# A change to a kernel

A Trainium2 kernel in raw Bass. Each change is traced through the code before it is run; then its result is given, and at the end why.

## The inputs

From the reference program:

~~~python
kernel_name = 'mk_flamingo_gated_d2_seqx_r4_b9f3e1'
~~~

The reference program's inputs, by name, type and shape:

~~~text
x: float32 [32, 112, 256]
ctx_512: float32 [32, 375, 128]
g_xattn: float32 [2]
g_ffn: float32 [2]
L0_xattn_Wq: float32 [256, 256]
L0_xattn_bq: float32 [256]
L0_xattn_Wk: float32 [128, 256]
L0_xattn_bk: float32 [256]
L0_xattn_Wv: float32 [128, 256]
L0_xattn_bv: float32 [256]
L0_xattn_Wo: float32 [256, 256]
L0_xattn_bo: float32 [256]
L0_ffn_wf: float32 [256, 256]
L0_ffn_uf: float32 [256, 256]
L0_ffn_bf: float32 [256]
L0_ffn_wi: float32 [256, 256]
L0_ffn_ui: float32 [256, 256]
L0_ffn_bi: float32 [256]
L0_ffn_wc: float32 [256, 256]
L0_ffn_uc: float32 [256, 256]
L0_ffn_bc: float32 [256]
L0_ffn_wo: float32 [256, 256]
L0_ffn_uo: float32 [256, 256]
L0_ffn_bo: float32 [256]
L0_ffn_in_c: float32 [256]
L1_xattn_Wq: float32 [256, 1024]
L1_xattn_Wk: float32 [128, 1024]
L1_xattn_Wv: float32 [128, 1024]
L1_xattn_Wo: float32 [1024, 256]
L1_xattn_bo: float32 [256]
L1_ffn_centroids: float32 [64, 256]
L1_ffn_expert_biases: float32 [64]
L1_ffn_Ws_up: float32 [256, 128]
L1_ffn_Ws_down: float32 [128, 256]
L1_ffn_W_up: float32 [64, 256, 128]
L1_ffn_W_down: float32 [64, 128, 256]
~~~

## The kernel

This version passes the check below. Parts that the changes do not touch are left out, as marked.

~~~python
import math
from contextlib import ExitStack
import concourse.bass as bass
from concourse import mybir
from concourse.alu_op_type import AluOpType as ALU
F32 = mybir.dt.float32
U32 = mybir.dt.uint32
I32 = mybir.dt.int32
ACT = mybir.ActivationFunctionType
AX = mybir.AxisListType.X
P = 128
LN_EPS = 1e-5
# ... lines 13 to 15 left out
BANKS = 8
# ... lines 17 to 59 left out
class Lanes:
    def __init__(self, order, n_seq):
        self.order, self.n_seq = order, n_seq
        self.lane = {name: lane for _, _, name, lane in order}
        self.n = {(lane, k): sum(x[1] == k and x[3] == lane for x in order)
                  for lane in set(self.lane.values()) for k in ("pre", "post", "own")}
    def before(self, i, name):
# ... lines 67 to 79 left out
        for _, kind, x, of in self.order:
# ... lines 81 to 84 left out
    def out(self, j, name):
        if isinstance(j, int) and j < 0:
            return 0
        kind = next(k for _, k, x, _ in self.order if x == name)
        return self.before(j + {"pre": -1, "post": 1, "own": 0}[kind], name) + 1
    def run(self, hooks, i, h, par, first=False, last=False):
        for slot, kind, name, _ in self.order:
# ... lines 92 to 113 left out
def experts_shape(t):
    NB, NQ, _ = t["x"].shape
# ... lines 116 to 119 left out
def allocate(nc, es, t):
    def sb(name, shape):
        return es.enter_context(nc.sbuf_tensor(name, shape, F32))
# ... lines 123 to 127 left out
    w = dict(
        ident=sb("ident", [P, P]),
# ... lines 130 to 139 left out
        earlier=sb("earlier", [P, P]),
# ... lines 141 to 145 left out
def allocate_a(nc, es, t):
    def sb(name, shape):
        return es.enter_context(nc.sbuf_tensor(name, shape, F32))
# ... lines 149 to 179 left out
    sp.dma_start(to.ctxn[par][:, :full, :], rows[:full * P].rearrange("(c p) d -> p c d", p=P)).then_inc(to.ctx_in[par], 16)
    sp.dma_start(to.ctxn[par][:NK - full * P, full, :], rows[full * P:]).then_inc(to.ctx_in[par], 16)
def setup(nc, t, w, bank, first):
    NB, NQ, D = t["x"].shape
    H, CC = 16, D // P
    DK0 = D // H
    E = t["L1_ffn_W_up"].shape[0]
    with ExitStack() as es:
        def sb(name, shape):
            return es.enter_context(nc.sbuf_tensor(name, shape, F32))
        def sem(name):
            return es.enter_context(nc.semaphore(name))
        cen, bo_raw, g_raw = sb("cen", [E, D]), sb("bo_raw", [P, 2, D]), sb("g_raw", [P, 4])
        CAP, _ = experts_shape(t)
        region_i = es.enter_context(nc.sbuf_tensor("region_i", [P, E], I32))
        more = sem("more_consts")
        in_c, nat = sb("in_c", [P, CC]), sb("nat", [P, len(GATE_WEIGHTS), CC, D])
        rows_i = es.enter_context(nc.sbuf_tensor("rows_i", [P, 3], I32))
        halved = sem("rows_halved")
        loaded, consts = sem("loaded"), sem("consts")
        g_ready, scaled = sem("g_ready"), sem("scaled")
        nat_in = [sem(f"nat_in{n}") for n in range(len(GATE_WEIGHTS))]
        written, evacuated, state = sem("set_written"), sem("set_evacuated"), sem("state_zeroed")
        chunked = "(c p) n -> p c n"
        column = "(c p) -> p c"
        loads = [
            (g_raw[:, 0:2], bcast(t["g_xattn"], 2)), (g_raw[:, 2:4], bcast(t["g_ffn"], 2)),
            (w["wq0"][:], t["L0_xattn_Wq"].rearrange(chunked, p=P)),
            (w["wo0"][:], t["L0_xattn_Wo"].rearrange(chunked, p=P)),
            (w["wk0"][:], t["L0_xattn_Wk"]), (w["wv0"][:], t["L0_xattn_Wv"]),
            (w["bv0"][:, 0:D], bcast(t["L0_xattn_bv"], D)), (w["bv0"][:, D:2 * D], bcast(t["L0_xattn_bv"], D)),
            (bo_raw[:, 0, :], bcast(t["L0_xattn_bo"], D)), (bo_raw[:, 1, :], bcast(t["L1_xattn_bo"], D)),
            (w["bo_ffn"][:], bcast(t["L0_ffn_bo"], D)), (w["ebias"][:], bcast(t["L1_ffn_expert_biases"], E)),
            (cen[:], t["L1_ffn_centroids"]),
        ]
        columns = [
            (w["bq0"], "L0_xattn_bq"), (w["bk0"], "L0_xattn_bk"), (w["gate_bias"][:, 0, :], "L0_ffn_bf"),
            (w["gate_bias"][:, 1, :], "L0_ffn_bi"), (w["gate_bias"][:, 2, :], "L0_ffn_bc"), (in_c, "L0_ffn_in_c"),
        ]
        n_loads = len(loads) + len(columns)
        EARLY = 6
        with nc.Block() as block:
            @block.sync
            def _(sp):
                for dst, src in loads:
                    sp.dma_start(dst, src).then_inc(loaded, 16)
                for j in range(2):
                    load_sequence(sp, t, first, j, j)
                for dst, name in columns:
                    sp.dma_start(dst[:], t[name].rearrange(column, p=P), allow_slow_non_contiguous=True).then_inc(loaded, 16)
            @block.gpsimd
            def _(pool):
                ident = w["ident"]
                nc.gpsimd.memset(ident[:], 0.0).then_inc(consts, 1)
                nc.gpsimd.memset(w["neg_half"][:], -0.5).then_inc(consts, 1)
                nc.gpsimd.memset(w["ones"][:], 1.0).then_inc(more, 1)
                nc.gpsimd.memset(w["earlier"][:], 1.0).then_inc(more, 1)
                nc.gpsimd.memset(w["chosen"][:], 0.0).then_inc(more, 1)
                nc.gpsimd.iota(region_i[:], pattern=[[CAP // 8, 64]], base=0, channel_multiplier=0).then_inc(more, 1)
                pool.wait_ge(consts, 2)
                nc.gpsimd.affine_select(out=ident[:], in_=ident[:], compare_op=ALU.not_equal, fill=1.0, base=0,
                                        pattern=[[-1, P]], channel_multiplier=1).then_inc(consts, 1)
                nc.gpsimd.iota(rows_i[:, 0:1], pattern=[[0, 1]], base=0, channel_multiplier=1).then_inc(halved, 1)
                pool.wait_ge(more, 4)
                nc.gpsimd.affine_select(out=w["earlier"][:], in_=w["earlier"][:], compare_op=ALU.is_gt, fill=0.0, base=0,
                                        pattern=[[1, P]], channel_multiplier=-1).then_inc(more, 1)
            @block.scalar
            def _(act):
                for n, name in enumerate(GATE_WEIGHTS):
                    act.dma_start(nat[:, n], t[f"L0_ffn_{name}"].rearrange(chunked, p=P)).then_inc(nat_in[n], 16)
                act.wait_ge(loaded, 16 * n_loads)
                nc.scalar.activation(w["g_tanh"][:], g_raw[:], ACT.Tanh).then_inc(g_ready, 1)
            @block.tensor
            def _(pe):
                used = [0]
                def start():
                    n = used[0]
                    used[0] += 1
                    if n >= BANKS:
                        pe.wait_ge(evacuated, n - BANKS + 1)
# ... lines 260 to 267 stand in the diff
                            mm = pe.transpose(b[:, ic * D + mc * P:ic * D + mc * P + P],
                                              nat[:, n, mc, ic * P:(ic + 1) * P], ident[:])
# ... lines 270 to 282 stand in the diff
                used = [0]
                def evacuate(dst, n):
                    b = bank[used[0] % BANKS]
                    used[0] += 1
                    dve.wait_ge(written, used[0])
                    nc.vector.tensor_copy(dst, b[:, 0:n]).then_inc(evacuated, 1)
                for name in GATE_WEIGHTS[:EARLY]:
                    evacuate(flat(w[name + "T"][:]), CC * D)
                evacuate(flat(w["cenT"][:]), CC * E)
                dve.wait_ge(g_ready, 1)
                for n in range(2):
                    nc.vector.tensor_scalar(w["tgbo"][n][:], bo_raw[:, n, :], w["g_tanh"][:, n:n + 1], None, ALU.mult).then_inc(scaled, 1)
                nc.vector.tensor_scalar(w["gate_bias"][:, 0:2, :], w["gate_bias"][:, 0:2, :], 0.5, None, ALU.mult).then_inc(scaled, 1)
                dve.wait_ge(halved, 1)
                nc.vector.tensor_scalar(rows_i[:, 1:2], rows_i[:, 0:1], 4, None, ALU.arith_shift_right).then_inc(halved, 1)
                dve.wait_ge(halved, 2)
                nc.vector.tensor_scalar(rows_i[:, 2:3], rows_i[:, 1:2], 1, None, ALU.bitwise_and).then_inc(halved, 1)
                dve.wait_ge(halved, 3)
                nc.vector.tensor_scalar(w["half"][:, 1:2], rows_i[:, 2:3], float(DK0) ** -0.5, None, ALU.mult).then_inc(halved, 1)
                dve.wait_ge(halved, 4)
                nc.vector.tensor_scalar(w["half"][:, 0:1], w["half"][:, 1:2], -1.0, float(DK0) ** -0.5, ALU.mult, ALU.add).then_inc(halved, 1)
                dve.wait_ge(halved, 5)
                for e in range(2):
                    nc.vector.tensor_scalar(w["bq0h"][:, e, :], w["bq0"][:], w["half"][:, e:e + 1], None, ALU.mult).then_inc(scaled, 1)
                dve.wait_ge(state, 1)
                for c in range(CC):
                    nc.vector.tensor_scalar(w["cT"][:, c, :], w["cT"][:, c, :], in_c[:, c:c + 1], None, ALU.add).then_inc(scaled, 1)
                dve.wait_ge(more, 5)
                nc.vector.tensor_scalar(w["region"][:], region_i[:], 8.0, 1.0, ALU.mult, ALU.add).then_inc(scaled, 1)
                for name in GATE_WEIGHTS[EARLY:]:
                    evacuate(flat(w[name + "T"][:]), CC * D)
                dve.wait_ge(scaled, 6 + CC)
def layer0_phase(nc, t, w, bank, arriving, x1pre_d, ctxT_d, rows_d):
    x, ctx = t["x"], t["ctx_512"]
    NB, NQ, D = x.shape
    NK = ctx.shape[1]
    H, CC = 16, D // P
    DK = D // H
    KEYS = key_chunks(NK)
    KC = len(KEYS)
    NT = H // 4
    NV = 2
    assert D == 2 * P and ctx.shape[2] == P and DK == 16
    uses = Lanes(ORDER_A, NB)
    s_bank, pt_bank = bank[0:4], bank[4:6]
    lane_bank = {"dve": bank[6], "act": bank[7]}
    ident, g_tanh = w["ident"], w["g_tanh"]
    LEAD = 4
    RING = 8
    PT_RING = 16
    DVE_KEEPS = (3, )
    def head(n):
        return 8 * (n // 8) + 2 * (n % 4) + n // 4 % 2
    def loads(j, par):
        return (j - par) * 8 + 16
    def kept_by_dve(n):
        return n % 4 in DVE_KEEPS
    def kept(i, n):
        if n < 0:
            i, n = i - 1, H + n
        mine = sum(kept_by_dve(m) for m in range(n))
        each = len(DVE_KEEPS) * NT
        return each * i + mine, (H - each) * i + n - mine
    def place(name):
        return [x for _, _, x, _ in uses.order].index(name)
    def later(*names):
        return max(names, key=place)
    for one, other in (("ctxT", "k0"), ("ctxT", "k1"), ("ctxT", "v01"), ("ctxT", "v2"), ("xT", "q"), ("va1", "wo"), ("wo", "lnT"),
                       ("lnT", "gate_f"), ("lnT", "gate_i"), ("lnT", "gate_g"), ("lnT", "h_in")):
        assert place(one) < place(other)
    last_post = later("gate_f", "gate_i", "gate_g", "h_in")
    with ExitStack() as es:
        def sb(name, shape):
            return es.enter_context(nc.sbuf_tensor(f"{name}_0", shape, F32))
        def sem(name):
            return es.enter_context(nc.semaphore(f"{name}_0"))
        kT = [sb(f"kT{n}", [P, CC, NK]) for n in range(2)]
        qT = [sb(f"qT{n}", [P, CC, 2, NQ]) for n in range(2)]
        ctxn, xt, x_in, ctx_in = arriving.ctxn, arriving.xt, arriving.x_in, arriving.ctx_in
        ctxT = sb("ctxT", [P, NK])
# ... lines 363 to 368 left out
        CAP, _ = experts_shape(t)
# ... lines 370 to 392 left out
        with nc.Block() as block:
            @block.sync
            def _(sp):
# ... lines 396 to 435 left out
            def _(pe):
# ... lines 437 to 446 left out
                def turn(i, n):
                    wait_kept(pe, i, n - 1)
                    pe.wait_ge(exped, H * i + n + 1)
                    for c in range(KC):
                        mm = pe.transpose(pt_bank[n % 2][:, c * NQ:(c + 1) * NQ],
                                          prob[:, n % RING, c * P:(c + 1) * P], ident[:NQ, :NQ])
# ... lines 453 to 458 left out
                def values(v):
                    def f(i, par, n):
# ... lines 461 to 463 left out
                        for g in (2 * v, 2 * v + 1):
                            for c, (_, size) in enumerate(KEYS):
# ... lines 466 to 472 left out
                def transposed(name, src, ready):
                    def f(j, par, n):
                        misc = lane(name, n)
                        pe.wait_ge(ready, j + 1)
                        for c in range(CC):
                            mm = pe.transpose(misc[:, c * NQ:(c + 1) * NQ], src[:, c * P:(c + 1) * P], ident[:NQ, :NQ])
# ... lines 479 to 488 left out
                def ctx_transposed(j, par, n):
                    misc = lane("ctxT", n)
                    pe.wait_ge(ctx_in[par], 2 * loads(j, par))
                    for c, (k, size) in enumerate(KEYS):
                        mm = pe.transpose(misc[:, k:k + size], ctxn[par][:size, c, :], ident[:size, :size])
# ... lines 494 to 509 left out
                def inverse(v):
                    def f(p, par, n):
                        misc = lane(f"r{v}", n)
                        pe.wait_ge(expanded, NV * p + v + 1)
                        left(pe.transpose(misc[:, :NQ], rexp[:, v, :], ident[:NQ, :NQ]), f"r{v}")
# ... lines 515 to 577 left out
            def _(act):
# ... lines 579 to 651 left out
            def _(dve):
# ... lines 653 to 782 left out
                for _, kind, name, _ in uses.order:
# ... lines 784 to 793 left out
            def _(pool):
# ... lines 795 to 816 left out
def layer1_phase(nc, t, w, bank, x1pre_d, ctxT_d, rows_d, x3_d, wdn, wup, table, beyond, in_wq):
# ... lines 818 to 830 left out
    s_bank, pt_bank = bank[0:4], bank[4:6]
    lane_bank = {"dve": bank[6], "act": bank[7]}
    ident, g_tanh = w["ident"], w["g_tanh"]
# ... lines 834 to 842 left out
    def place(name):
        return [x for _, _, x, _ in uses.order].index(name)
# ... lines 845 to 853 left out
    with ExitStack() as es:
        def sb(name, shape):
            return es.enter_context(nc.sbuf_tensor(f"{name}_1", shape, F32))
        def sem(name):
            return es.enter_context(nc.semaphore(f"{name}_1"))
# ... lines 859 to 891 left out
        CAP, N = experts_shape(t)
# ... lines 893 to 895 left out
        upto, picked, ahead, more = (in_wq([P, E]) for _ in range(4))
# ... lines 897 to 926 left out
        with nc.Block(no_gpsimd_drain=True) as block:
            @block.sync
            def _(sp):
# ... lines 930 to 970 left out
            def _(pe):
# ... lines 972 to 979 left out
                def turn(i, n):
                    wait_kept(pe, i, n - 1)
                    pe.wait_ge(exped, H * i + n + 1)
                    for c in range(KC):
                        mm = pe.transpose(pt_bank[n % 2][:, c * NQ:(c + 1) * NQ],
                                          prob[:, n % RING, c * P:(c + 1) * P], ident[:NQ, :NQ])
# ... lines 986 to 994 left out
                def values(g):
                    def f(i, par, n):
# ... lines 997 to 999 left out
                        for a in range(2):
                            for c, (_, size) in enumerate(KEYS):
                                for b in range(2):
                                    m = 4 * g + 2 * a + b
                                    mm = pe.matmul(out[DK * b:DK * b + DK, a * NQ:(a + 1) * NQ], vals[:size, c, DK * m:DK * m + DK],
                                                   pT[:size, m % PT_RING, c * NQ:(c + 1) * NQ], start=(c == 0), stop=(c == KC - 1))
                        left(mm, f"va{g}")
                    return f
                def transposed(name, src, ready):
                    def f(j, par, n):
                        misc = lane(name, n)
                        pe.wait_ge(ready, j + 1)
                        for c in range(CC):
                            mm = pe.transpose(misc[:, c * NQ:(c + 1) * NQ], src[:, c * P:(c + 1) * P], ident[:NQ, :NQ])
                        left(mm, name)
                    return f
                def q(g):
                    def f(j, par, n):
                        misc = lane(f"q{g}", n)
                        other_lane(f"q{g}", j, "xT")
                        for a in range(4):
                            p = 4 * g + a
                            for c in range(CC):
                                mm = pe.matmul(misc[:, a * NQ:(a + 1) * NQ], w["wq1"][:, c, p * P:(p + 1) * P], xT[:, c, :],
                                               start=(c == 0), stop=(c == CC - 1))
                        left(mm, f"q{g}")
                    return f
                def k(p):
                    def f(j, par, n):
                        misc = lane(f"k{p}", n)
                        pe.wait_ge(ctx_in[par], loads(j, par))
                        mm = pe.matmul(misc[:, :NK], w["wk1"][:, p * P:(p + 1) * P], ctxT[par][:], start=True, stop=True)
                        left(mm, f"k{p}")
                    return f
                def v(half, c):
                    def f(j, par, n):
                        misc = lane(f"v{half}{c}", n)
                        pe.wait_ge(ctx_in[par], loads(j, par))
                        k, size = KEYS[c]
                        mm = pe.matmul(misc[:size, :HALF], ctxT[par][:, k:k + size],
                                       w["wv1"][:, half * HALF:(half + 1) * HALF], start=True, stop=True)
                        left(mm, f"v{half}{c}")
                    return f
                def inverse(g):
                    def f(p, par, n):
                        misc = lane(f"r{g}", n)
                        pe.wait_ge(expanded, NT * p + g + 1)
                        for a in range(2):
                            mm = pe.transpose(misc[:, a * NQ:(a + 1) * NQ], rexp[:, g % 2, a * P:(a + 1) * P], ident[:NQ, :NQ])
                        left(mm, f"r{g}")
                    return f
                def wo(p, par, n):
                    misc = lane("wo", n)
                    for c in range(PAIRS):
                        mm = pe.matmul(misc[:NQ, :D], oT[par][:, c, :], w["wo1"][:, c, :], start=(c == 0), stop=(c == PAIRS - 1))
                    left(mm, "wo")
                def router(p, par, n):
                    misc = lane("router", n)
                    for c in range(CC):
                        mm = pe.matmul(misc[:NQ, :E], x1T[:, c, :], w["cenT"][:, c, :], start=(c == 0), stop=(c == CC - 1))
                    left(mm, "router")
                def rank(p, par, n):
                    misc = lane("rank", n)
                    pe.wait_ge(routed, N_ROUTER * p + 5)
                    wait(pe, placed, N_PLACED * p)
                    pe.matmul(misc[:NQ, :E], w["earlier"][:NQ, :NQ], rt[:, 4, :], start=True, stop=False)
                    mm = pe.matmul(misc[:NQ, :E], w["ones"][:NQ, :NQ], w["chosen"][:], start=False, stop=True)
                    left(mm, "rank")
                def shared_up(p, par, n):
                    misc = lane("shared_up", n)
                    other_lane("shared_up", p, "lnT")
                    for c in range(CC):
                        mm = pe.matmul(misc[:, :NQ], w["sup"][:, c, :], x1T[:, c, :], start=(c == 0), stop=(c == CC - 1))
                    left(mm, "shared_up")
                def shared_down(p, par, n):
                    misc = lane("shared_down", n)
                    pe.wait_ge(shared, 3 * (p + 1))
                    mm = pe.matmul(misc[:NQ, :D], hs[:], w["sdn"][:], start=True, stop=True)
                    left(mm, "shared_down")
                hooks = {"xT": transposed("xT", xln, x_normed), "wo": wo, "lnT": transposed("lnT", x1ln, y_normed),
                         "router": router, "rank": rank, "shared_up": shared_up, "shared_down": shared_down}
# ... lines 1081 to 1086 stand in the diff
                def next_scores(i, par, g, last):
                    if g + 1 < NT:
                        scores(i, par, g + 1)
                    elif not last:
                        scores(i + 1, 1 - par, 0)
                def body(i, par, first, last):
                    for g in range(NT):
                        n = 4 * g
                        uses.run(hooks, i, n, par, first, last)
                        next_scores(i, par, g, last)
                        uses.run(hooks, i, n + 1, par, first, last)
                        turn(i, n)
                        turn(i, n + 1)
                        uses.run(hooks, i, n + 2, par, first, last)
                        turn(i, n + 2)
                        turn(i, n + 3)
                        uses.run(hooks, i, n + 3, par, first, last)
                for i in range(NB):
                    body(i, i % 2, i == 0, i == NB - 1)
                def count():
                    pe.wait_ge(exped, H * NB)
                    pe.matmul(bank[0][:, :E], w["ones"][:NQ, :], w["chosen"][:], start=True, stop=False)
                    pe.matmul(bank[0][:, :E], w["ones"][:NQ, :], rt[:, 4, :], start=False, stop=True).then_inc(counted, 1)
                rank_alone = hooks["rank"]
                def rank_and_count(p, par, n):
                    rank_alone(p, par, n)
                    count()
                shared_down_alone = hooks["shared_down"]
                def table_and_shared_down(p, par, n):
                    pe.wait_ge(made, N_TABLE)
                    for column, of in enumerate((0, 2)):
                        for c in range(CH):
                            mm = pe.transpose(bank[2 + column][0:1, c * P:(c + 1) * P], found[:, of, c:c + 1], ident[:])
                        mm.then_inc(table_turned, 1)
                    shared_down_alone(p, par, n)
                hooks["rank"] = rank_and_count
                hooks["shared_down"] = table_and_shared_down
                uses.run(hooks, NB, None, 0, last=True)
                for c in range(CH):
                    pe.wait_ge(made, N_MADE - CH + c + 1)
                    mm = pe.matmul(bank[1][:, c * P:(c + 1) * P], w["ones"][:], overlaps[:, c * P:(c + 1) * P], start=True, stop=True)
                mm.then_inc(spread, 1)
                pe.wait_ge(table_kept, 2)
                pe.wait_ge(weighted, NB)
                for _ in range(36):
                    pe.transpose(bank[0][:, :P], ident[:], ident[:])
            def full(eng, lane, n):
                eng.wait_ge(lane_full[lane], n + 1)
                return lane_bank[lane]
            def valued(eng, i, g):
                wait(eng, lane_full["dve"], uses.out(i, f"va{g}"))
            def room_in_pT(eng, i, n):
                g = n // 4 - PT_RING // 4
                valued(eng, i if g >= 0 else i - 1, g % NT)
            def room_in_vals(eng, j, half):
                valued(eng, j - 1, 2 * half + 1)
            @block.scalar
            def _(act):
                def exponentials(i, par, n):
                    r = n % 4
                    act.wait_ge(maxed, H * i + n + 1)
                    if n == 0:
                        wait(act, inverted, NT * (i - 1))
                    wait(act, turned, H * i + n + 1 - RING)
                    nc.scalar.activation(prob[:, n % RING, :NK], s_bank[r][:NQ, :NK], ACT.Exp, bias=nmax[:, r:r + 1],
                                         accum_out=rsum[:, par, n:n + 1]).then_inc(exped, 1)
                def keep_turned(i, n):
                    act.wait_ge(turned, H * i + n + 1)
                    room_in_pT(act, i, n)
                    nc.scalar.copy(pT[:, n % PT_RING, :], pt_bank[n % 2][:, :KC * NQ]).then_inc(kept_act, 1)
                def q(g):
                    def f(j, par, n):
                        misc = full(act, "act", n)
                        wait(act, scored, H * (j - 1))
                        nc.scalar.activation(flat(qT[par][:, 4 * g:4 * g + 4, :]), misc[:, :4 * NQ], ACT.Copy,
                                             scale=float(DK) ** -0.5).then_inc(lane_free["act"], 1)
                    return f
                def k(p):
                    def f(j, par, n):
                        misc = full(act, "act", n)
# ... lines 1167 to 1236 left out
            def _(dve):
# ... lines 1238 to 1397 left out
                for _, part in parts_x:
# ... lines 1399 to 1439 left out
                def tile_counts():
# ... lines 1441 to 1444 left out
                    step(nc.vector.tensor_scalar(tiles_i[:, 0, :], bank[0][:, :E], float(P - 1), None, ALU.add))
                    step(nc.vector.tensor_scalar(final[:, :E], bank[0][:, :E], -float(P), 0.0, ALU.add, ALU.max))
# ... lines 1447 to 1462 left out
                def keep_table():
                    to = table.rearrange("o (n k) -> o n k", k=2)
                    for column in range(2):
                        dve.wait_ge(table_turned, column + 1)
                        nc.vector.tensor_copy(to[:, :, column], bank[2 + column][0:1, :CH * P]).then_inc(table_kept, 1)
                def overlapped():
                    step(nc.vector.tensor_tensor(found[:, 3, :], found[:, 3, :], found[:, 2, :], ALU.subtract))
                    for c in range(CH):
                        step(nc.vector.tensor_scalar(overlaps[:, c * P:(c + 1) * P], ident[:], found[:, 3, c:c + 1], None, ALU.mult))
                    assert done[0] == N_MADE
                    dve.wait_ge(spread, 1)
                    nc.vector.tensor_scalar(beyond, bank[1][:, :CH * P], tau[:, 0:1], float(NOWHERE), ALU.is_gt, ALU.mult)
# ... lines 1475 to 1495 left out
            def _(pool):
# ... lines 1497 to 1570 left out
def expert_phase(nc, t, w, bank, rows_d, results_d, x3_d, out, table, beyond, hid, wup, wdn):
    NB, NQ, D = t["x"].shape
    E = t["L1_ffn_W_up"].shape[0]
    CAP, N = experts_shape(t)
# ... lines 1575 to 1579 left out
    with ExitStack() as es:
        def sem(name):
            return es.enter_context(nc.semaphore(name))
        def sb(name, shape):
            return es.enter_context(nc.sbuf_tensor(name, shape, F32))
# ... lines 1585 to 1592 left out
        ident = w["ident"]
# ... lines 1594 to 1599 left out
        got = [of([P, 2, RUN + GAP]) for of in (in_wup, in_wdn) for _ in range(EACH)]
# ... lines 1601 to 1626 left out
        with nc.Block() as block:
            @block.sync
            def _(sp):
# ... lines 1630 to 1647 left out
            def _(pool):
# ... lines 1649 to 1656 left out
            def _(pe):
                def turn_rows(n, b):
                    pe.wait_ge(x_in[b], passes(n, b, RB) + 16)
                    for c in range(CC):
                        mm = pe.transpose(bank[b % 2][:, c * P:(c + 1) * P], xr[:, b, c * P:(c + 1) * P], ident[:])
                    mm.then_inc(x_turned, 1)
                def up(n, b, e):
                    pe.wait_ge(xT_out, n + 1)
                    for c in range(CC):
                        mm = pe.matmul(bank[2 + b % 2][:, :P], xrT[:, b % 2, c * P:(c + 1) * P],
# ... lines 1667 to 1669 left out
                def turn_hidden(n, b):
                    pe.wait_ge(silued, n + 1)
                    pe.transpose(bank[4 + b % 2][:, :P], hid[:, b % 2, :], ident[:]).then_inc(h_turned, 1)
                def down(n, b, e):
                    pe.wait_ge(hT_out, n + 1)
                    pe.matmul(bank[6 + b % 2][:, :D], hidT[:, b % 2, :], wdn[:, bass.ds(e, 1), :].rearrange("p o d -> p (o d)"),
# ... lines 1676 to 1695 left out
                for _ in range(20):
                    pe.transpose(bank[6][:, :P], ident[:], ident[:])
# ... lines 1698 to 1708 left out
            def _(dve):
                def keep_xT(n, b):
                    dve.wait_ge(x_turned, n + 1)
                    nc.vector.tensor_copy(xrT[:, b % 2, :], bank[b % 2][:, :D]).then_inc(xT_out, 1)
                def keep_hT(n, b):
                    dve.wait_ge(h_turned, n + 1)
                    nc.vector.tensor_tensor(dest[:, b:b + 1], xr[:, b % RB, D:D + 1], beyond[:, bass.ds(n, 1)], ALU.add)
                    nc.vector.tensor_copy(hidT[:, b % 2, :], bank[4 + b % 2][:, :P]).then_inc(hT_out, 1)
# ... lines 1717 to 1736 left out
            def _(act):
                def silu(n, b):
                    act.wait_ge(upped, n + 1)
                    nc.scalar.activation(hid[:, b % 2, :], bank[2 + b % 2][:, :P], ACT.Silu).then_inc(silued, 1)
                def keep_result(n, b):
                    wait(act, res_out[b % RES], passes(n, b, RES))
                    act.wait_ge(downed, n + 1)
                    nc.scalar.activation(res[:, b % RES, :], bank[6 + b % 2][:, :D], ACT.Copy, scale=xr[:, b % RB, D + 1:D + 2]).then_inc(res_made, 1)
# ... lines 1745 to 1764 left out
def build_kernel(nc, t, out):
    NB, NQ, D = t["x"].shape
    E = t["L1_ffn_W_up"].shape[0]
    CAP, N = experts_shape(t)
# ... lines 1769 to 1774 left out
    with ExitStack() as es:
        def sb(name, shape, dt=F32):
            return es.enter_context(nc.sbuf_tensor(name, shape, dt))
        bank = [es.enter_context(nc.psum_tensor(f"bank{n}", [P, 512], F32)) for n in range(BANKS)]
        w = allocate(nc, es, t)
        with ExitStack() as layer0:
            w |= allocate_a(nc, layer0, t)
            arriving = Arriving(nc, layer0, t)
            setup(nc, t, w, bank, arriving)
            layer0_phase(nc, t, w, bank, arriving, x1pre_d, ctxT_d, rows_d)
        with ExitStack() as weights:
# ... lines 1786 to 1790 left out
            layer1_phase(nc, t, w, bank, x1pre_d, ctxT_d, rows_d, x3_d, wdn, wup, table, beyond, in_wq)
            expert_phase(nc, t, w, bank, rows_d, results_d, x3_d, out, table, beyond, hid, wup, wdn)
# ... lines 1793 to 1812 left out
~~~

## The check

Each version is built for the chip and then run in the instruction-level simulator with its race detector on. The run must end, and the outputs must be finite and agree with the reference within bounds. A version can fail by a data race, a semaphore race, a deadlock, NaN or inf, wrong values, a read of memory that it has not written, or a refusal by the build. The simulator fills memory that was never written with NaN and refuses most reads of bytes that still belong to an earlier tile. The race detector takes semaphore waits and drains, with what follows from them, as order. Queue order serves between TensorE's matmuls and transposes, except in the row-tile case below; on another engine it does not order a compute instruction's write after an earlier compute instruction's read, whatever the distance. It also counts as data races, when nothing orders them, two engines on one PSUM bank and 32-partition quadrant, reads included; two matmuls from different row tiles of one tiling mode into one bank and quadrant; and two Pool instructions in which different Q7 cores both read or both write the same 16 partitions, the cores being counted from each operand's start partition. A wait on an engine's compute instruction covers its earlier compute instructions. Most reads of SBUF or PSUM bytes last written under another tensor's name are refused, padding included.

## Change 1, to the kernel above

~~~diff
--- before.py
+++ after.py
@@ -260,8 +260,12 @@
                     return bank[n % BANKS]
                 ident = w["ident"]
                 pe.wait_ge(consts, 3)
+                def turn_nothing(b, times):
+                    for _ in range(times):
+                        pe.transpose(b[:, :P], ident[:], ident[:])
                 def turn_gate(n):
                     b = start()
+                    turn_nothing(b, 24 if n == 0 else 8)
                     pe.wait_ge(nat_in[n], 16)
                     for ic in range(CC):
                         for mc in range(CC):
@@ -270,13 +274,15 @@
                     mm.then_inc(written, 1)
                 for n in range(EARLY):
                     turn_gate(n)
+                b = start()
+                turn_nothing(b, 8)
                 pe.wait_ge(loaded, 16 * n_loads)
-                b = start()
                 for ic in range(CC):
                     mm = pe.transpose(b[:, ic * E:(ic + 1) * E], cen[:, ic * P:(ic + 1) * P], ident[:E, :E])
                 mm.then_inc(written, 1)
                 for n in range(EARLY, len(GATE_WEIGHTS)):
                     turn_gate(n)
+                turn_nothing(start(), 24)
             @block.vector
             def _(dve):
                 nc.vector.memset(w["cT"][:], 0.0).then_inc(state, 1)
@@ -1081,6 +1087,8 @@
                 hooks |= {f"q{g}": q(g) for g in range(2)} | {f"k{p}": k(p) for p in range(PAIRS)}
                 hooks |= {f"v{half}{c}": v(half, c) for half in range(2) for c in range(KC)} | {f"r{g}": inverse(g) for g in range(NT)}
                 hooks |= {f"va{g}": values(g) for g in range(NT)}
+                for _ in range(36):
+                    pe.transpose(bank[0][:, :P], ident[:], ident[:])
                 uses.run(hooks, -1, None, 1, first=True)
                 pe.wait_ge(prob_padded, 1)
                 scores(0, 0, 0)
~~~

### Trace

1. The hunks, in order.
   - Hunk 1 adds `turn_nothing(b, times)`, which issues fp32 transposes of `ident` into `b[:, :P]` with no increment. It is called in `turn_gate` after `start()`, 24 times for n = 0 and otherwise 8.
   - Hunk 2 moves `b = start()` ahead of `pe.wait_ge(loaded, 16 * n_loads)` and adds 8 dummies into the centroid bank. It also adds `turn_nothing(start(), 24)` after the last gate.
   - Hunk 3 puts 36 dummies into `bank[0][:, :P]` at the head of the layer-1 PE stream.

2. Operands. Do the dummies read `ident` before it is made? Pool zeroes it, waits `consts` 2, and `affine_select` raises `consts` to 3. PE does `pe.wait_ge(consts, 3)` just before the definition. The output is [128,128] fp32, 512 bytes in a 2 KiB bank, with SBUF inputs and a PSUM output. That is legal for TensorE, and the passing tail has the same form, `pe.transpose(bank[0][:, :P], ident[:], ident[:])`.

3. `start()` counts by hand. Gates n = 0..5 use banks 0..5, and the centroids take n = 6, bank 6. None of these wait, since n < 8, and each bank has no earlier user in this block. The gates after EARLY follow from n = 7 in bank 7. If there is a ninth start, it is n = 8, bank 0, behind `evacuated` ≥ 1. The length of `GATE_WEIGHTS` is not printed, so call it L. The extra start is then n = L + 1.

4. Can a dummy land in a bank that DVE is still copying? In `turn_gate` the dummies come after `start()`, so behind the same wait as the real transposes. DVE evacuates in the same order: six gates, centroids, remaining gates. Evacuation k therefore frees bank (k−1)%8. For the extra start with L = 8, n = 9 gives bank 1 and a wait for `evacuated` ≥ 2, which is the copy of bank 1. DVE may then be copying bank 0 or bank 7, which are other banks. For another L the formula `n - BANKS + 1` names the previous occupant likewise, or there is none. No collision.

5. Does DVE read too early? `written` is still raised only by the last real transpose of each group. A wait on it covers earlier PE instructions, dummies included. The extra start raises nothing and DVE expects nothing for it, so `used` on the DVE side stays in step.

6. Do identity values survive into results? A gate group rewrites columns `ic * D + mc * P` for 2 × 2 blocks, 512 columns in all. The centroid group writes `ic * E` for E = 64 (the iota pattern has 64 entries), columns 0..127, exactly the `CC * E` copied. Reused banks in the passing code already depend on fp32 transposes overwriting. Nothing leaks.

7. Row tiles: dummies contract over 128 rows, while the centroid transposes use `ident[:E, :E]`, 64 rows from partition 0, into the same bank 6. No completion wait on PE lies between them. Is that a race across row tiles? The PSUM page of the Trainium skill limits the hazard to different row tiles of one tiling mode. A full-array tile and a 64-row tile at row 0 are different modes and share rows 0..63, so they are not two distinct tiles of one mode. Queue order serves.

8. Deadlock in setup. Moving `start()` adds no wait at n = 6. The extra start needs at most early evacuations, which depend on gate transposes already issued. `loaded` comes from DMAs that wait on nothing from PE. It closes.

9. End of setup into layer 0. The 24 dummies in bank 1 (for L = 8) are followed by layer-0 scores in `s_bank = bank[0:4]`. Layer 0's later consumers wait on later PE instructions, which cover the dummies. Scores need projections that other engines evacuate after waiting on PE, so even small row tiles are ordered after them.

10. Layer 1 start. Can layer 0 still be reading `bank[0]`? The last users are the maximum and the exponential. In layer 0, `turn` has `pe.wait_ge(exped, H * i + n + 1)` for every head, up to H·NB, so PE has already seen the last exponential. The maximum feeds that exponential, though layer 0's line for it is left out. The end of the earlier Block also separates the phases.

11. After the 36 dummies, scores for head 0 use bank 0, probably with 64-row tiles. Before that, `q` runs `other_lane(f"q{g}", j, "xT")`. The evacuation of xT waits on a PE instruction later than the dummies, so they are complete. The exponential reads `[:NQ, :NK]`, which the scores, not shown, must already fill. `ident` has no layer-1 writer in the printed lines, and `lane_full` counts are untouched.

12. Weighing: no fault found. The riskiest new access is the 128-row dummy group ahead of the 64-row centroid transposes in bank 6, closed by queue order between tiles of different modes. Next is the final group, closed by `pe.wait_ge(evacuated, n - BANKS + 1)`. The forecast is a pass.

Verdict before the run: it passes the check (chance of passing: 94 in 100).

### Result

The version passed the check.

## Why change 1 passed

A near version failed with a data race:

~~~text
PsumBankConflict: PSUM bank conflict (core 0): PE WRITE(bank6) and the earlier DVE READ(bank6) both use PSUM bank 6, partitions 0-31, and nothing orders them: the earlier instruction is DVE instruction #8 and engine PE is only synchronized with DVE instructions through #2.
Prior Instruction I-279 : DVE TensorCopy wait:S[set_written]>=7 out=[dt.float32@cenT_set:[[128, 128], [1, 128]]] in=[dt.float32@bank6_set:[[512, 128], [1, 128]]]  update:S[set_evacuated]++1
[cut]
~~~

From that version to this one:

~~~diff
--- before.py
+++ after.py
@@ -283,5 +283,5 @@
                 for n in range(EARLY, len(GATE_WEIGHTS)):
                     turn_gate(n)
-                turn_nothing(b, 24)
+                turn_nothing(start(), 24)
             @block.vector
             def _(dve):
~~~

The place most easily broken is the last line of the PE block, `turn_nothing(start(), 24)`. These dummies write PSUM after the gate groups, while DVE may still be copying earlier banks out. `start()` moves to the next bank and runs `pe.wait_ge(evacuated, n - BANKS + 1)`.

The near version wrote `turn_nothing(b, 24)` instead. There `b` is the outer name, bank 6, from the centroid group; the `b` inside `turn_gate` is local. The message names the pair: the PE write to bank6 against DVE instruction #8, the `cenT_set` copy that waits `set_written` ≥ 7. PE was synchronized with DVE only through #2. Counting the `cT` memset as #1, that is the first evacuation, so PE's highest wait was `evacuated` ≥ 1, made by start n = 8. The copy of bank 6 is evacuation 7, which nothing awaited.

So there are nine group starts, and the extra one is n = 9: bank 1, wait for `evacuated` ≥ 2, exactly the copy of bank 1's only earlier group. The dummies no longer write bank 6, so the reported pair is gone, and that wait orders them after the copy of bank 1.

The deciding rule is that two engines on one bank and quadrant, reads included, need an order. It comes from the message and from the Trainium skill's PSUM page. Other new accesses ran clean in the simulator; none has a chip run here.

The trace in hindsight. Step 4 decided it: it ties each bank's reuse to its previous occupant's evacuation, and its case L = 8 (n = 9, bank 1, `evacuated` ≥ 2) is the real one, which the near message confirms. 

Step 4's remark on banks 0 or 7 is only part of the range: after evacuation 2, DVE may be anywhere from bank 2 through 7, then 0. Step 12 put the bank 6 centroid dummies ahead of the final group; the near run shows the final group was the place that broke.

Steps 9 to 11 rested on left-out score, maximum and projection lines. "probably with 64-row tiles" and the Block's end as a separator were guesses. The pass settles these doubts, and step 7's row tiles, for the simulator only.

To carry over. When warm-up transposes are added after a ring of PSUM banks, check that each takes its bank through the ring's own wait: a bank name kept from an earlier group can still be under another engine's read.
